# A change to a kernel

A Trainium2 kernel in raw Bass. Each change is traced through the code before it is run; then its result is given, and at the end why.

## The inputs

From the reference program:

~~~python
kernel_name = 'mk_flamingo_gated_d4_seqx_r4_de1ee5'
~~~

The reference program's inputs, by name, type and shape:

~~~text
x: float32 [8, 256, 256]
ctx_1024: float32 [8, 256, 256]
mask_Bx1xSxS2_ik1: int32 [8, 1, 256, 256]
g_xattn: float32 [4]
g_ffn: float32 [4]
L0_ffn_routing_token: float32 [256]
L0_ffn_light_gamma: float32 [256]
L0_ffn_light_w1: float32 [256, 128]
L0_ffn_light_b1: float32 [128]
L0_ffn_light_w2: float32 [128, 256]
L0_ffn_light_b2: float32 [256]
L0_ffn_heavy_gamma: float32 [256]
L0_ffn_heavy_w1: float32 [256, 1024]
L0_ffn_heavy_b1: float32 [1024]
L0_ffn_heavy_w2: float32 [1024, 256]
L0_ffn_heavy_b2: float32 [256]
L1_xattn_Wq: float32 [256, 256]
L1_xattn_bq: float32 [256]
L1_xattn_Wk: float32 [256, 256]
L1_xattn_bk: float32 [256]
L1_xattn_Wv: float32 [256, 256]
L1_xattn_bv: float32 [256]
L1_xattn_Wo: float32 [256, 256]
L1_xattn_bo: float32 [256]
L1_ffn_Wr: float32 [256, 8]
L1_ffn_W1: float32 [8, 256, 1024]
L1_ffn_b1: float32 [8, 1024]
L1_ffn_W2: float32 [8, 1024, 256]
L1_ffn_b2: float32 [8, 256]
L2_xattn_W_q: float32 [256, 256]
L2_xattn_W_k: float32 [256, 256]
L2_xattn_W_v: float32 [256, 256]
L2_xattn_W_o: float32 [256, 256]
L2_xattn_b_o: float32 [256]
L2_ffn_norm_weight: float32 [256]
L2_ffn_gate_w: float32 [8, 256]
L2_ffn_w1: float32 [8, 512, 256]
L2_ffn_b1: float32 [8, 512]
L2_ffn_w2: float32 [8, 256, 512]
L2_ffn_b2: float32 [8, 256]
L3_xattn_Wq: float32 [256, 256]
L3_xattn_bq: float32 [256]
L3_xattn_Wkv: float32 [256, 512]
L3_xattn_bkv: float32 [512]
L3_xattn_Wo: float32 [256, 256]
L3_xattn_bo: float32 [256]
L3_ffn_w1: float32 [1024, 256]
L3_ffn_conv_w: float32 [1024, 1, 3]
L3_ffn_conv_b: float32 [1024]
L3_ffn_w2: float32 [256, 1024]
~~~

## The kernel

This version passes the check below. Parts that the changes do not touch are left out, as marked.

~~~python
from contextlib import ExitStack
import numpy as np
import concourse.bass as bass
from concourse import mybir
F32 = mybir.dt.float32
F32R = mybir.dt.float32r
BF16 = mybir.dt.bfloat16
I32 = mybir.dt.int32
U32 = mybir.dt.uint32
ALU = mybir.AluOpType
ACT = mybir.ActivationFunctionType
AX = mybir.AxisListType
ds = bass.ds
P = 128
B, S, D = 8, 256, 256
HEADS, DH = 16, 16
T = B * S
TILES = T // P
KC = D // P
GROUPS = T // 512
PAIRS = HEADS // 2
STEPS = B * PAIRS
# ... lines 23 to 51 left out
OUT = {0: B, 1: B, 2: B, 3: B}
# ... lines 53 to 67 left out
def build(nc, io, upto=8):
    ctx = ExitStack()
    with ctx:
        def sb(name, shape, dt=F32, stack=ctx):
            return stack.enter_context(nc.sbuf_tensor(name, shape, dt))
        def sem(name, n=None):
            if n is None:
                return ctx.enter_context(nc.semaphore(name))
            return [ctx.enter_context(nc.semaphore(f"{name}{i}")) for i in range(n)]
# ... lines 77 to 137 left out
        xn2f = sb("xn2f", [P, 2, 4, D], F32, ft)
        f0 = ExitStack()
        w0h = sb("w0h", [P, W0], F32R, f0)
        w0l = sb("w0l", [P, W0], F32R, f0)
        x0h = sb("x0h", [P, KC, T], F32R, f0)
        x0l = sb("x0l", [P, KC, T], F32R, f0)
        h0f = sb("h0f", [P, 2, 512], F32, f0)
        h0h = sb("h0h", [P, 3, 512], F32R, f0)
        h0l = sb("h0l", [P, 3, 512], F32R, f0)
        b2b = sb("b2b", [P, 2, D], F32, f0)
        f0.close()
        f3 = ExitStack()
        nT = sb("nT", [P, KC, T], BF16, f3)
        bcast = sb("bcast", [P, GROUPS, 512], F32, f3)
        hid = sb("hid", [P, 2, NJ3, 512], F32, f3)
        act3 = sb("act3", [P, 2, NJ3, 512], F32, f3)
        n2 = sb("n2", [P, NJ3, 512], BF16, f3)
        q3g = sb("q3g", [P, 2, 4, 4], F32, f3)
        amx = sb("amx", [P, 512], F32, f3)
        f3.close()
        ft.close()
        ws.close()
        fs = ExitStack()
        weights = sb("weights", [P, 3, 2, RING], F32R, fs)
        xn2 = sb("xn2", [P, 2, 4, D], F32, fs)
        rs = ExitStack()
        lgT = sb("lgT", [8, 512], F32, rs)
        rs.close()
        xg = sb("xg", [P, 2, D], F32, fs)
        xh = sb("xh", [P, 2, KC, P], F32R, fs)
        xl = sb("xl", [P, 2, KC, P], F32R, fs)
        hn = sb("hn", [P, 8 * P], F32, fs)
        hh = sb("hh", [P, 8, P], F32R, fs)
        hl = sb("hl", [P, 8, P], F32R, fs)
        bb = sb("bb", [P, 3 * BIAS], F32, fs)
        tile_of = sb("tile_of", [P, 2, TILES], F32, fs)
        row_of = sb("row_of", [P, 2, TILES], F32, fs)
        ids = sb("ids", [P, 2 * TILES, 2 * AHEAD], BF16, fs)
        idx = sb("idx", [P, NT], U32, fs)
        late = sb("late", [P, NT - 4 * AHEAD, D], F32, fs)
        fs.close()
        in_row = wide[:, 2048:4096].bitcast(BF16).rearrange("p (j n) -> p j n", n=P)
        def tile_in(i, p):
            if isinstance(i, int) and 2 <= i < AHEAD:
                return wide[:, T - (AHEAD - i) * D:T - (AHEAD - i - 1) * D]
            return xg[:, p]
        def home(i):
            flat = lambda x: x.rearrange("p a t d -> p (a t d)")
            where = (wide[:, 2048:4096], flat(xng[:]), flat(xn2[:]), late[:].rearrange("p i d -> p (i d)"))[i // AHEAD - 1]
            return where[:, i % AHEAD * D:(i % AHEAD + 1) * D]
        rest = NT - AHEAD
        ids_late = hn[:].bitcast(BF16)[:, 0:4 * TILES * rest].rearrange("p (j n) -> p j n", n=2 * rest)
        lgs, mx8, ix8 = (hn[:, r * P:(r + 1) * P].bitcast(F32 if r < 2 else U32).rearrange("p (t e) -> p t e", e=8)
                         for r in range(3))
        def place(e):
            return (e + 1) % 3
        def w_hi(e):
            return weights[:, place(e), 0]
        def w_lo(e):
            return weights[:, place(e), 1]
        def w_raw(e):
            return wslot[:, e] if e < 2 else w_lo(e).bitcast(F32)
        w1q = wslot[:, 0, 2048:2048 + KC * H3 // 2].bitcast(BF16).rearrange("p (c h) -> p c h", c=KC)
        w2q = wslot[:, 1, 2048:2048 + NJ3 * D // 2].bitcast(BF16).rearrange("p (j d) -> p j d", d=D)
        diag = lambda j, tap: wslot[:, (3 * j + tap) // 8, 3072 + (3 * j + tap) % 8 * P:3072 + ((3 * j + tap) % 8 + 1) * P]
        yg = wslots.rearrange("p (r d) -> p r d", d=D)
        stage_i = wproj[:].rearrange("p w c n -> p (w c n)").bitcast(I32).rearrange("p (b m n) -> p b m n", b=2, m=2)
        mask_b = wslots[:, 4096:8192].bitcast(BF16).rearrange("p (b m n) -> p b m n", b=B, m=2)
        v_in = wslots[:, 0:4096].rearrange("p (t d) -> p t d", d=D)
        probs2 = xng[:].rearrange("p a t d -> p (a t d)").rearrange("p (n q) -> p n q", q=512)
        size = wide[:].rearrange("p (c t) -> p c t", t=512)
        def probs_at(t, h):
            return probs[:, 2 * (t % 2) + h, :] if t % 4 < 2 else probs2[:, 2 * (t % 2) + h, :]
        def biases(l, e):
            return bb[:, place(e) * BIAS:place(e) * BIAS + D + NJ[l] * P]
        def ctx_at(g):
            return xnT[:, :, g * 512:(g + 1) * 512]
        xt = nc.dram_tensor("x_tokens", (T, D), F32, kind="Internal").ap()
        ys = nc.dram_tensor("ys_sorted", (NT * P, D), F32, kind="Internal").ap()
        parts = nc.dram_tensor("qk_parts", (2, 2, 2 * DH, PAIRS, T), F32, kind="Internal").ap()
        PS = ctx.enter_context(nc.psum_tensor("PS", [P, 8, 512], F32))
        const_in, later_in = sem("const_in"), sem("later_in")
        x_in = sem("x_in", GROUPS)
        v0_in = sem("v0_in")
        consts = sem("consts")
        padded = sem("padded")
        gates = sem("gates")
        U = 2 * LAYERS
        ln_s, ln_v, ln_a, ln_x = sem("ln_s"), sem("ln_v", U), sem("ln_a"), sem("ln_x")
        xn_ready, xT_mm, xT_done = sem("xn_ready"), sem("xT_mm"), sem("xT_done")
        wproj_in, ctx_in = sem("wproj_in"), sem("ctx_in", GROUPS)
        k_mm, v_mm, q_mm = sem("k_mm"), sem("v_mm"), sem("q_mm")
        khi_done, klo_done = sem("khi_done"), sem("klo_done")
        qhi_done, qlo_done, v_done = sem("qhi_done"), sem("qlo_done"), sem("v_done")
        k_out, q_out = sem("k_out", 2), sem("q_out", 2)
        stack_in = sem("stack_in", SLOTS)
        mt_done, row_in = sem("mt_done"), sem("row_in", 4)
        nat_mm, max_done = sem("nat_mm"), sem("max_done")
        maxT_mm = sem("maxT_mm")
        sc_mm, exp_done = sem("sc_mm"), sem("exp_done")
        pv_mm, pv_done = sem("pv_mm"), sem("pv_done")
        oT_mm, rc_done, o_done = sem("oT_mm"), sem("rc_done"), sem("o_done")
        mask_in, mask_done = sem("mask_in", 2), sem("mask_done")
        oTr_mm, oTr_done = sem("oTr_mm"), sem("oTr_done")
        wo_mm, xo_done = sem("wo_mm"), sem("xo_done", LAYERS)
        lg_mm, lg_done, lgn_mm, route_e = sem("lg_mm"), sem("lg_done"), sem("lgn_mm"), sem("route_e")
        route_v = [None] + sem("route_v", 2)
        w0_in, w_in, wg_in = sem("w0_in"), sem("w_in", 2), sem("wg_in")
        h_mm, h_done = {0: sem("h0_mm"), 3: sem("h3_mm")}, {0: sem("h0_done"), 3: sem("h3_done")}
        x0l_done, w0_scaled, w0h_done, w0l_done = sem("x0l_done"), sem("w0_scaled"), sem("w0h_done"), sem("w0l_done")
        h0h_done, h0l_done = sem("h0h_done"), sem("h0l_done")
        y_mm, y_done = {0: sem("y0_mm"), 3: sem("y3_mm")}, sem("y_done", LAYERS)
        bias_in, pos_mm, placed, tables = sem("bias_in"), sem("pos_mm"), sem("placed"), sem("tables")
        pre_done, split_hi, split_done, late_in = sem("pre_done"), sem("split_hi"), sem("split_done"), sem("late_in", 3)
        xt_out, hot_done, idx_mm, idx_done, xq_in = sem("xt_out"), sem("hot_done"), sem("idx_mm"), sem("idx_done"), sem("xq_in", 2 + (AHEAD - 2) // 2)
        xg_in, xg_mm, xh_done, xl_done = sem("xg_in", 2), sem("xg_mm"), sem("xh_done"), sem("xl_done")
        e_done, hid_mm, gelu_done = sem("e_done"), sem("hid_mm"), sem("gelu_done")
        ht_mm, hh_done, hl_done = sem("ht_mm"), sem("hh_done"), sem("hl_done")
        tiles_done, yo_done, ys_out, yg_in = sem("tiles_done"), sem("yo_done"), sem("ys_out", 2), sem("yg_in", 8)
        bias_scaled, bias_added = sem("bias_scaled"), sem("bias_added")
        q3_mm, q3_v, q3_p = sem("q3_mm"), sem("q3_v"), sem("q3_p")
        row_mm, bc_done, tap_done, cv_v, cv_done = sem("row_mm"), sem("bc_done"), sem("tap_done"), sem("cv_v"), sem("cv_done")
        diag_done, cv_mm = sem("diag_done"), sem("cv_mm")
        amx_mm, hrow_mm, q3_rows = sem("amx_mm"), sem("hrow_mm"), sem("q3_rows")
        silu_done, n2_done = sem("silu_done"), sem("n2_done")
        out_done = sem("out_done")
        lo_l = [l for l in range(LAYERS) if 2 * l < upto]
        ffn = lambda l: 2 * l + 1 < upto
        def ln_ready(l, u):
            if u == 0:
                return x_in[GROUPS - 1], 16
            if u % 2:
                return xo_done[l], OUT[l]
            return y_done[l - 1], FED[l - 1]
        def xT_bank(u, g):
            if u in HALVES:
                return (4, 6, 0, 2)[g]
            return 2 * g if u == 0 else 2 * (g % 2) if u != 2 else 0
        def q_bank(l, g):
            return 4 if g % 2 else 6
        def stored(out, l, g):
            n = GROUPS * l + g
            return out[n % 2], 32 * (n // 2 + 1)
        def rows_of(n, r, g):
            return parts[n][:, DH * r:DH * r + DH].rearrange("h d c t -> (d c) h t")[:, :, g * 512:(g + 1) * 512]
        def hid_bank(p):
            return 6 if p else 1
        def fed(l):
            return (yo_done, NT * l) if l in (1, 2) else (y_done[l], FED[l])
        def added(k):
            return k // 4 * 4 + (1, 3, 2, 4)[k % 4]
        def xn_slot(u, g):
            if u % 2 and g >= 2:
                return (xn2 if u in (3, 5) else xn2f)[:, g - 2]
            return xng[:, g % 2]
        block = ctx.enter_context(nc.Block())
        @block.sync
        def _(sp):
            def load_ctx(g):
                sp.dma_start(ctx_at(g), io["ctxT"][:, g * 512:(g + 1) * 512].rearrange("(c p) t -> p c t", p=P)
                             ).then_inc(ctx_in[g], 16)
            for g in range(GROUPS):
                sp.dma_start(x_res[:, 4 * g:4 * g + 4, :],
                             io["x"][g * 512:(g + 1) * 512, :].rearrange("(t p) d -> p t d", p=P)).then_inc(x_in[g], 16)
                if g == 0:
                    sp.dma_start(ident[:], io["ident"]).then_inc(const_in, 16)
                    sp.dma_start(cols[:], io["cols"]).then_inc(const_in, 16)
                load_ctx(g)
            def store_k(l, g):
                sp.wait_ge(khi_done, GROUPS * l + g + 1)
                sp.wait_ge(klo_done, GROUPS * l + g + 1)
                for r, part in enumerate((k_hi(g), k_lo(g))):
                    sp.dma_start(rows_of(1, r, g), part.bitcast(F32)).then_inc(k_out[g % 2], 16)
            def store_q(l, g):
                sp.wait_ge(qhi_done, GROUPS * l + g + 1)
                sp.wait_ge(qlo_done, GROUPS * l + g + 1)
                for r, part in enumerate((q_hi(g), q_lo(g))):
                    sp.dma_start(rows_of(0, r, g), part.bitcast(F32)).then_inc(q_out[g % 2], 16)
            def load_ternary():
                sp.wait_ge(y_done[2], 24)
                sp.dma_start(wslot[:, 0, 0:2048].rearrange("p (c h) -> p c h", c=KC),
                             io["W1_3"].rearrange("(c p) h -> p c h", p=P)).then_inc(w0_in, 16)
                sp.dma_start(wslot[:, 1, 0:2048].rearrange("p (j d) -> p j d", d=D),
                             io["W2_3"].rearrange("(j p) d -> p j d", p=P)).then_inc(w0_in, 16)
            def load_proj(l):
                sp.wait_ge(xo_done[l - 1], B)
                sp.dma_start(wproj[:], io[f"wproj_{l}"].rearrange("w (c p) n -> p w c n", p=P)
                             ).then_inc(wproj_in, 16)
                sp.dma_start(bob[:], io[f"bo_{l}"]).then_inc(wproj_in, 16)
            for l in lo_l:
                if l in (1, 2):
                    if l == 2:
                        sp.wait_ge(lg_mm, GROUPS)
                    sp.dma_start(wg[:], io[f"wg_{l}"].rearrange("(c p) e -> p c e", p=P)).then_inc(wg_in, 16)
                if l == 0:
                    def load_mask(b):
                        for m, name in enumerate(("mask", "maskT")):
                            sp.dma_start(stage_i[:, b % 2, m].rearrange("p (a n) -> p a n", a=2),
                                         io[name][b * S:(b + 1) * S, :].rearrange("(a p) n -> p a n", p=P)
                                         ).then_inc(mask_in[b % 2], 16)
# ... lines 338 to 348 stand in the diff
                    for g in range(GROUPS):
                        store_q(l, g)
                else:
                    for g in range(GROUPS):
                        store_k(l, g)
                    if l == 3:
                        load_ternary()
# ... lines 356 to 362 stand in the diff
                    sp.wait_ge(v_done, GROUPS)
                    sp.dma_start(wslots[:, 0:KC * NJ[0] * P].rearrange("p (c h) -> p c h", c=KC),
                                 io["W1_0"].rearrange("(c p) h -> p c h", p=P)).then_inc(w0_in, 16)
                    sp.wait_ge(sc_mm, 2 * PAIRS)
                    sp.dma_start(wslots[:, KC * NJ[0] * P:W0].rearrange("p (j d) -> p j d", d=D),
                                 io["W2_0"].rearrange("(j p) d -> p j d", p=P)).then_inc(w0_in, 16)
                    sp.dma_start(ys[2 * T:], io["ctx"][0:NT * P - 2 * T, :]).then_inc(later_in, 16)
                    sp.dma_start(tri[:], io["tri"]).then_inc(later_in, 16)
                    sp.dma_start(iotas[:], io["iotas"]).then_inc(later_in, 16)
                if not ffn(l):
                    continue
                if l == 0:
                    sp.wait_ge(xo_done[0], B)
                    sp.dma_start(b2b[:], io["b2_0"]).then_inc(later_in, 16)
                    for g in range(GROUPS):
                        load_ctx(g)
                    load_proj(1)
                if l in (1, 2):
                    sp.wait_ge(xo_done[l], B)
                    for g in range(GROUPS):
                        sp.wait_ge(xn_ready, GROUPS * (2 * l + 1) + g + 1)
                        sp.dma_start(xt[g * 512:(g + 1) * 512, :].rearrange("(t p) d -> p t d", p=P), xn_slot(2 * l + 1, g)
                                     ).then_inc(xt_out, 16)
                    n0 = NT * (l - 1)
                    def load_tile(i, p):
                        sp.wait_ge(xg_mm, n0 + i - AHEAD + 1 if i < AHEAD + 2 else n0 + i - 1)
                        sp.dma_start(xg[:, p], home(i)).then_inc(xg_in[p], 16)
                    def store_tile(i, p):
                        sp.wait_ge(yo_done, n0 + i + 1)
                        sp.dma_start(ys[P * i:P * (i + 1), :], yo[:, p]).then_inc(ys_out[p], 16)
                    for i in range(AHEAD - 3):
                        store_tile(i, i % 2)
                    for i in range(AHEAD, NT):
                        if i in LATE:
                            n = LATE.index(i)
                            sp.wait_ge(late_in[n], 16 * (LATE[n + 1] - i) * l)
                        load_tile(i, i % 2)
                        if 0 <= i - 2 * AHEAD - 2 < GROUPS:
                            load_ctx(i - 2 * AHEAD - 2)
                        store_tile(i - 3, (i - 3) % 2)
                    load_proj(l + 1)
                    for i in range(NT - 3, NT):
                        store_tile(i, i % 2)
            if upto == 8:
                for g in range(GROUPS):
                    sp.wait_ge(y_done[3], 4 * (g + 1))
                    sp.dma_start(io["out"].rearrange("(t p) d -> p t d", p=P)[:, 4 * g:4 * g + 4, :],
                                 x_res[:, 4 * g:4 * g + 4, :]).then_inc(out_done, 16)
                sp.wait_ge(out_done, 16 * GROUPS)
            else:
                if upto % 2:
                    sp.wait_ge(xo_done[upto // 2], OUT[upto // 2])
                else:
                    sp.wait_ge(*ln_ready(upto // 2, upto))
                sp.dma_start(io["out"].rearrange("(t p) d -> p t d", p=P), x_res[:]).then_inc(out_done, 16)
                sp.wait_ge(out_done, 16)
        @block.gpsimd
        def _(pool):
            nc.gpsimd.memset(zero[:], 0.0).then_inc(padded, 1)
            def pad_v():
                nc.gpsimd.memset(v_heads(0, TILES)[:, :, :, DH:DH + 1], 1.0).then_inc(padded, 1)
                nc.gpsimd.memset(vpad[:, :, HEADS * (DH + 1):], 0.0).then_inc(padded, 1)
            pad_v()
            def load_expert(l, e):
                slot, h = e % 2, NJ[l] * P
                nc.gpsimd.dma_start(w_raw(e)[:, 0:KC * h].rearrange("p (c h) -> p c h", c=KC),
                                    io[f"W1_{l}"][e * D:(e + 1) * D, :].rearrange("(c p) h -> p c h", p=P)
                                    ).then_inc(w_in[slot], 16)
                nc.gpsimd.dma_start(w_raw(e)[:, KC * h:2 * KC * h].rearrange("p (j d) -> p j d", d=D),
                                    io[f"W2_{l}"][e * h:(e + 1) * h, :].rearrange("(j p) d -> p j d", p=P)
                                    ).then_inc(w_in[slot], 16)
            def load_stack(l, b, at):
                of, h = (1, 0)[at // 2], at % 2
                if at == 0 and b >= SLOTS:
                    pool.wait_ge(sc_mm, 2 * STEPS * l + 2 * PAIRS * (b - SLOTS + 1))
                if at == 0 and b == SLOTS - 1:
                    for g in range(GROUPS):
                        pool.wait_ge(*stored(k_out, l, g))
                if at == 0 and b < SLOTS:
                    nc.gpsimd.dma_start(stack[MAXROW:MAXROW + 65:64, b % SLOTS, 1].rearrange("p c n -> p (c n)"),
                                        io["ones_rows"]).then_inc(stack_in[b % SLOTS], 16)
                pool.wait_ge(*stored((q_out, k_out)[of], l, b // 2))
                rows = lambda r, n: stack[64 * h + DH * r:64 * h + DH * (r + n), b % SLOTS, of]
                part = parts[of, h][:, :, b * S:(b + 1) * S]
                first, both = (0, 1) if of else (2, 0)
                nc.gpsimd.dma_start(rows(first, 1), part[0:DH]).then_inc(stack_in[b % SLOTS], 16)
                nc.gpsimd.dma_start(rows(both, 2), part).then_inc(stack_in[b % SLOTS], 16)
            def scale_bo(l):
                pool.wait_ge(wproj_in, PROJ_IN[l])
                pool.wait_ge(gates, 1)
                nc.gpsimd.tensor_scalar(bob[:], bob[:], tg[:, l:l + 1], None, ALU.mult).then_inc(bias_scaled, 1)
            def add_bo(l, b):
                if b == 0:
                    pool.wait_ge(bias_scaled, 2 + l)
                    pool.wait_ge(xn_ready, GROUPS * (2 * l + 1))
                x = x_res[:, 2 * b:2 * b + 2, :]
                nc.gpsimd.tensor_tensor(x, x, bob[:].unsqueeze(1).broadcast_to([P, 2, D]), ALU.add).then_inc(bias_added, 1)
            def put_rows(l, n):
                j, c, b = QUADS * l + n, 2 * n % PAIRS, 2 * n // PAIRS
                pool.wait_ge(mt_done, j + 1)
                nc.gpsimd.dma_start(stack[MAXROW:MAXROW + 65:64, b % SLOTS, 0, c:c + 2, :].rearrange("p c n -> p (c n)"),
                                    mt[:, j % 4, :]).then_inc(row_in[j % 4], 16)
            for l in lo_l:
                if l:
                    pool.wait_ge(*fed(l - 1))
                    pad_v()
                if l in (1, 2) and ffn(l):
                    if l == 1:
                        pool.wait_ge(y_mm[0], GROUPS * NJ[0])
                        pool.wait_ge(sc_mm, 2 * STEPS)
                    else:
                        pool.wait_ge(y_done[1], FED[1])
                    for e in range(2):
                        load_expert(l, e)
                if l == 0:
                    def make_mask(b):
                        pool.wait_ge(mask_in[b % 2], 32 * (b // 2 + 1))
# ... lines 480 to 487 stand in the diff
                    make_mask(0)
                    for at in range(4):
                        load_stack(0, 0, at)
                    make_mask(1)
                else:
                    for at in range(4):
                        load_stack(l, 0, at)
# ... lines 495 to 505 stand in the diff
                        add_bo(l, n - 4)
                    if (n + 7) // 4 < B:
                        load_stack(l, (n + 7) // 4, (n + 3) % 4)
                if l == 3 and ffn(3):
                    pool.wait_ge(o_done, QUADS * 4)
                    for j, c in enumerate(CONV_PE):
                        for tap in range(3):
                            nc.gpsimd.tensor_scalar(diag(j, tap), ident[:], col("conv_w", tap * NJ3 + c), None, ALU.mult
                                                    ).then_inc(diag_done, 1)
                if l == 0 and ffn(0):
                    pool.wait_ge(w0_in, 32)
                    w1 = wslots[:, 0:KC * NJ[0] * P].rearrange("p (c h) -> p c h", c=KC)
                    for c in range(KC):
                        nc.gpsimd.tensor_scalar(w1[:, c, 0:P], w1[:, c, 0:P], col("gamma_l", c), None, ALU.mult
                                                ).then_inc(w0_scaled, 1)
                        nc.gpsimd.tensor_scalar(w1[:, c, P:], w1[:, c, P:], col("gamma_h", c), None, ALU.mult
                                                ).then_inc(w0_scaled, 1)
                    for w in range(2):
                        pool.wait_ge(w0h_done, w + 1)
                        at = slice(w * W0 // 2, (w + 1) * W0 // 2)
                        nc.gpsimd.tensor_tensor(w0l[:, at], wslots[:, at], w0h[:, at].bitcast(F32), ALU.subtract
                                                ).then_inc(w0l_done, 1)
                    pool.wait_ge(later_in, 64)
                    nc.gpsimd.tensor_tensor(b2b[:, 0, :], b2b[:, 0, :], b2b[:, 1, :], ALU.add).then_inc(bias_scaled, 1)
                    pool.wait_ge(bias_scaled, 1)
                    nc.gpsimd.tensor_scalar(b2b[:, 0, :], b2b[:, 0, :], tg[:, 4:5], None, ALU.mult).then_inc(bias_scaled, 1)
                    pool.wait_ge(bias_scaled, 2)
                    pool.wait_ge(xn_ready, 2 * GROUPS)
                    for g in range(GROUPS):
                        x = x_res[:, 4 * g:4 * g + 4, :]
                        nc.gpsimd.tensor_tensor(x, x, b2b[:, 0, :].unsqueeze(1).broadcast_to([P, 4, D]), ALU.add
                                                ).then_inc(bias_added, 1)
                if l in (1, 2) and ffn(l):
                    n = 2 * KC * NJ[l] * P
                    def load_biases(e):
                        nc.gpsimd.dma_start(biases(l, e), io[f"b_{l}"][e * P:(e + 1) * P, :]).then_inc(bias_in, 16)
                    def split(e):
                        slot = e % 2
                        w, wh, wl = w_raw(e)[:, 0:n], w_hi(e)[:, 0:n], w_lo(e)[:, 0:n]
                        pool.wait_ge(w_in[slot], 32 * (EXPERTS // 2 * (l - 1) + e // 2 + 1))
                        nc.gpsimd.tensor_tensor(wh, w, zero[:].broadcast_to([P, n]), ALU.add).then_inc(split_hi, 1)
                        pool.wait_ge(split_hi, SPLITS * (l - 1) + 2 * CUTS + e - 1)
                        pool.wait_ge(bias_in, 16 * (EXPERTS * (l - 1) + e + 1))
                        nc.gpsimd.tensor_tensor(wl, w, wh.bitcast(F32), ALU.subtract).then_inc(split_done, 1)
                    def fetch(e):
                        if e == 2:
                            pool.wait_ge(split_done, EXPERTS * (l - 1) + 2)
                        else:
                            pool.wait_ge(tiles_done, pool.value_load(upto_e[0:1, e - 3:e - 2], min_val=1, max_val=2 * NT + 2))
                            nc.gpsimd.tensor_tensor(gone[:, 0:1], zero[:], zero[:], ALU.add)
                        load_expert(l, e)
                        if e > 2:
                            load_biases(e)
                    def gather(i, into):
                        return nc.gpsimd.indirect_dma_start(into, None, xt, bass.IndirectOffsetOnAxis(idx[:, i:i + 1], 0))
                    def gather_late(n):
                        for i in range(LATE[n], LATE[n + 1]):
                            gather(i, home(i)).then_inc(late_in[n], 16)
                    pool.wait_ge(xo_done[l], B)
                    for e in range(2):
                        load_biases(e)
                    pool.wait_ge(xt_out, 16 * GROUPS * l)
                    pool.wait_ge(idx_done, 2 * l - 1)
                    for i in range(AHEAD):
                        gather(i, tile_in(i, i % 2)).then_inc(xq_in[i if i < 2 else 1 + i // 2], 16)
                    pool.wait_ge(idx_done, 2 * l)
                    gather_late(0)
                    pool.wait_ge(tables, l)
                    pool.wait_ge(bias_in, 16 * (EXPERTS * (l - 1) + 2))
                    load_biases(2)
                    fetch(2)
                    for e in range(2, EXPERTS):
                        if e > 2:
                            fetch(e)
                        if e == 3:
                            gather_late(2)
                        split(e)
                        if e == 2:
                            gather_late(1)
                    pool.wait_ge(split_done, EXPERTS * l)
# ... lines 586 to 595 left out
        def _(pe):
# ... lines 597 to 692 left out
            def scores_nat(l, t):
# ... lines 694 to 699 left out
                if c == 0:
                    loads = sum(x % SLOTS == b % SLOTS for x in range(B)) * l + b // SLOTS + 1
# ... lines 702 to 735 left out
            def mask_key(t):
                if t % PAIRS == 0:
                    pe.wait_ge(mask_done, t // PAIRS + 1)
# ... lines 739 to 770 left out
            def out_transposes(l, b):
                b0, p = B * (l - 1) + b, b % 2
                pe.wait_ge(o_done, QUADS * l + QUADS // B * (b + 1))
# ... lines 774 to 780 left out
            def out_project(l, b):
                b0, p = B * (l - 1) + b, b % 2
# ... lines 783 to 1006 left out
            for l in lo_l:
# ... lines 1008 to 1010 left out
                if l:
                    out_transposes(l, 0)
                    for b in range(B):
                        if b + 1 < B:
# ... lines 1015 to 1023 left out
                if l in (1, 2):
# ... lines 1025 to 1029 left out
                    pe.wait_ge(xo_done[l], B)
# ... lines 1031 to 1038 left out
                if l:
                    pe.wait_ge(xo_done[l], B)
# ... lines 1041 to 1053 left out
        def _(act):
# ... lines 1055 to 1185 left out
            def take_oT(l, b):
                b0 = B * (l - 1) + b
# ... lines 1188 to 1325 left out
            for l in lo_l:
                project(l)
                attend(l)
                if l:
                    for b in range(B):
# ... lines 1331 to 1387 left out
        def _(dve):
# ... lines 1389 to 1547 left out
            def project(l):
                if l == 0:
                    for g in range(GROUPS + 2):
                        if g < GROUPS:
                            dve.wait_ge(x_in[g], 16)
# ... lines 1553 to 1582 left out
            def maximum(l, t, h):
# ... lines 1584 to 1589 left out
                if l == 0:
                    b = t // PAIRS
                    if t % PAIRS == 0:
                        dve.wait_ge(mask_done, b + 1)
# ... lines 1594 to 1634 left out
            def add_out(l, more):
                for b in range(B):
                    dve.wait_ge(wo_mm, B * (l - 1) + b + 1)
                    dve.wait_ge(bias_added, GROUPS + B * (l - 1) + b + 1)
# ... lines 1639 to 1657 left out
                dve.wait_ge(xo_done[l], B)
                for t in range(2):
                    stats(2 * l + 1, 2 * B - 2 + t)
# ... lines 1661 to 1691 left out
            def add_out0(b):
                dve.wait_ge(o_done, QUADS // B * b + QUADS // B)
# ... lines 1694 to 2010 left out
            for l in lo_l:
                project(l)
                attend(l)
                if l == 0:
                    add_out0(B - 1)
                    stats_out0(B - 1)
# ... lines 2017 to 2052 left out
def layout(a):
# ... lines 2054 to 2068 left out
        np.arange(P, dtype=np.float32).reshape(P, 1),
    ]
    ctx = a["ctx_1024"].reshape(T, D)
    mask = a["mask_Bx1xSxS2_ik1"].reshape(B, S, S)
    out = constants()
    out.update({
        "x": c(a["x"].reshape(T, D)), "ctx": c(ctx), "ctxT": c(ctx.T[by_row]),
# ... lines 2076 to 2094 left out
def kernel(**inputs):
# ... lines 2096 to 2099 left out
    io = {name: nc.dram_tensor(name + "_dram", a.shape, mybir.dt.from_np(a.dtype), kind="ExternalInput").ap()
          for name, a in arrays.items()}
    io["out"] = nc.dram_tensor("out_dram", (T, D), F32, kind="ExternalOutput").ap()
    build(nc, io)
    got = run_bass_kernel_spmd(nc, [{name + "_dram": a for name, a in arrays.items()}], core_ids=[0])
    return got.results[0]["out_dram"].reshape(B, S, D)
~~~

## The check

Each version is built for the chip and then run in the instruction-level simulator with its race detector on. The run must end, and the outputs must be finite and agree with the reference within bounds. A version can fail by a data race, a semaphore race, a deadlock, NaN or inf, wrong values, a read of memory that it has not written, or a refusal by the build. The simulator fills memory that was never written with NaN and refuses most reads of bytes that still belong to an earlier tile.

## Change 1, to the kernel above

~~~diff
--- before.py
+++ after.py
@@ -338,11 +338,20 @@
                     for b in range(2):
                         load_mask(b)
                 if l == 0:
+                    def load_v(g):
+                        sp.dma_start(v_in[:, 4 * g:4 * g + 4, :],
+                                     io["ctx"][g * 512:(g + 1) * 512, :].rearrange("(t p) d -> p t d", p=P)).then_inc(v0_in, 16)
                     for g in range(GROUPS):
+                        if g == 2:
+                            load_v(0)
+                            sp.wait_ge(mask_done, 1)
+                            load_mask(2)
                         store_k(0, g)
                         store_q(0, g)
-                        if g == 1:
-                            sp.dma_start(v_in, io["ctx"].rearrange("(t p) d -> p t d", p=P)).then_inc(v0_in, 16)
+                    sp.wait_ge(mask_done, 2)
+                    load_mask(3)
+                    for g in range(1, GROUPS):
+                        load_v(g)
                 elif l == 1:
                     for g in range(GROUPS):
                         store_k(l, g)
@@ -356,7 +365,7 @@
                     for g in range(GROUPS):
                         store_q(l, g)
                 if l == 0:
-                    for b in range(2, B):
+                    for b in range(4, B):
                         sp.wait_ge(mask_done, b - 1)
                         load_mask(b)
                 if l == 0:
@@ -480,8 +489,7 @@
                         nc.gpsimd.tensor_scalar(mask_b[:, b], stage_i[:, b % 2], 0.0, MASKED, ALU.is_equal, ALU.mult
                                                 ).then_inc(mask_done, 1)
                     def take_v(g):
-                        if g == 0:
-                            pool.wait_ge(v0_in, 16)
+                        pool.wait_ge(v0_in, 16 * (g + 1))
                         nc.gpsimd.tensor_copy(v_heads(4 * g, 4)[:, :, :, 0:DH],
                                               v_in[:, 4 * g:4 * g + 4, :].rearrange("p t (h d) -> p t h d", d=DH)
                                               ).then_inc(v_done, 1)
@@ -495,11 +503,11 @@
                 for at in range(3):
                     load_stack(l, 1, at)
                 for n in range(QUADS):
-                    if l == 0 and n % 2 == 1 and n // 2 + 2 < B:
-                        make_mask(n // 2 + 2)
                     put_rows(l, n)
-                    if l == 0 and n < GROUPS:
-                        take_v(n)
+                    if l == 0 and n % 5 == 0 and n // 5 < GROUPS:
+                        take_v(n // 5)
+                    if l == 0 and n % 3 == 1 and n // 3 + 2 < B:
+                        make_mask(n // 3 + 2)
                     if l and n == 3:
                         scale_bo(l)
                     if l and 4 <= n < 4 + B:
~~~

### Trace

1. The hunks, in order.
 - SP, l = 0: the single `v_in` DMA (after the group 1 stores, v0_in +16) becomes `load_v(g)`, four DMAs of v_in tiles 4g..4g+3, each +16 on the same v0_in. `load_v(0)` and `load_mask(2)` move to the start of trip g = 2, and `load_mask(3)` and `load_v(1..3)` follow the stores.
 - SP: the later mask loop starts at b = 4.
 - Pool: `take_v(g)` waits for v0_in 16*(g+1) instead of one wait for 16.
 - Pool loop: `put_rows` goes first, `take_v` runs at n = 0, 5, 10, 15, and `make_mask(n // 3 + 2)` at n = 1, 4, 7, 10, 13, 16.

2. Sizes. B = 8, T = 2048, TILES = 16, GROUPS = 4. `put_rows` uses `c = 2 * n % PAIRS` and `b = 2 * n // PAIRS` with PAIRS = 8, so there are four quads per batch. `v_in` is wslots columns 0 to 4095, 16 tiles of 256. load_v(0) covers columns 0 to 1023, load_v(1) 1024 to 2047, load_v(2) 2048 to 3071 and load_v(3) 3072 to 4095. Together they fill the same bytes as the old DMA, and the pieces are disjoint from each other and from `mask_b` at 4096 to 8191.

3. Is load_v(0) earlier than the old load, hitting an older user of wslots? The old DMA was issued after store_q(0, 1). The new one is issued at the top of trip g = 2, which is the same place in SP's order, and load_v(1..3) are later still. No earlier write arises.

4. Mask staging. `stage_i` has two slots. `load_mask(2)` writes slot 0 after `sp.wait_ge(mask_done, 1)`, so `make_mask(0)` has finished reading it. `load_mask(3)` writes slot 1 after mask_done 2. For b = 4 the wait is mask_done 3, meaning make_mask(2) is done. On mask_in[0] the loads are for b = 0, 2, 4, 6, and each is issued only after the previous make_mask passed its wait. Pool expects `32 * (b // 2 + 1)`: 32 for b = 0, 64 for b = 2, 128 for b = 6. The two DMAs of one mask share a semaphore, but only their total is awaited. Both the slots and the counts hold.

5. Can SP and Pool block each other? SP waits for mask_done 1 before the group 2 stores. Pool's `make_mask(0)` runs before its first `load_stack`, and masks 0 and 1 were loaded by SP earlier, so that wait ends. `make_mask(1)` comes after load_stack(0, 0, 0..3), which need `stored(..., 0, 0)`, i.e. the group 0 stores, already issued. At b = SLOTS - 1 load_stack also waits for k_out of all groups; should that be batch 1, it follows make_mask(1), and SP issues all four groups needing only mask_done 1. SP's wait for mask_done 2 stands after those stores. No cycle there.

6. The Pool loop. make_mask(2) at n = 1 needs load_mask(2), issued in trip g = 2. make_mask(3) at n = 4 needs load_mask(3). make_mask(4) at n = 7 needs load_mask(4), issued at mask_done 3. The last, make_mask(7), runs at n = 16, while batch 7 begins at quad 28. Mask 2 is made at n = 1 against quad 8. take_v(1) at n = 5 serves tiles of batches 2 and 3, quad 8 on; take_v(3) at n = 15 serves quad 24 on. How far PE looks ahead when it waits for v_done is in left-out lines. SP's `sp.wait_ge(v_done, GROUPS)` follows the mask loop and is met at n = 15, so W1_0 still overwrites v_in only after all four copies. The printed lines show no deadlock.

7. Now v0_in. The lines are `.then_inc(v0_in, 16)` in each of four DMAs, and `pool.wait_ge(v0_in, 16 * (g + 1))` with values 16, 32, 48, 64. Is DMA g the only thing that can bring the count to 16*(g + 1)? The closing SP lines are `for g in range(1, GROUPS): load_v(g)`, with nothing between the three issues. All three can be in flight at once.

8. By the Trainium skill's DMA page, a DMA's 16 increments come from up to 16 engines that finish independently, and completion is not FIFO per issuing engine. It warns of exactly this arithmetic: with two DMAs in flight on one semaphore, a wait for 16*(k+1) can pass before DMA k has landed, because DMA k+1's early completions fill the count.

9. Trip g = 1 by hand: take_v(1) waits for 32. Suppose load_v(0) gave 16, load_v(1) has 14 of its engines done, and load_v(2) has 2. The count is 32, Pool reads v_in tiles 4 to 7, and two engines of load_v(1) still have partitions to write. Trip g = 2 waits for 48 with load_v(3) in flight and has the same hole. Trip g = 3 waits for 64, the full total, and is sound.

10. Does some other wait order the issues against the consumption? load_v(1) is held by mask_done 2. make_mask(1) is on Pool before the QUADS loop, hence before take_v(0). So mask_done 2 says nothing about load_v(0) having been awaited, and even the wait for 16 can be met by a mixture of load_v(0) and load_v(1..3). load_mask's semaphores are different ones and SP never waits for v0_in. Nothing closes it.

11. Is such sharing accepted elsewhere here? Resolved from the printed code: `x_in` and `ctx_in` are lists of one semaphore per group, `late_in` is waited on at whole-batch totals, and before `load_biases(2)` Pool waits for bias_in of the first two. Intermediate counts with unordered later loads in flight are avoided there; v0_in now has them.

12. The remaining operands: `take_v` still copies SBUF to SBUF on Pool, and the DMA is a plain HWDGE load, 128 partitions to SBUF. Both are legal, and no new space is taken.

13. Weighing. Masks, slots, liveness and bytes close as far as printed. The fault is v0_in: the waits at 16, 32 and 48 can each be met by increments of different unordered DMAs. The possible stale read of v_in is the consequence, and the ambiguous semaphore wait is what comes first. The forecast is that the race detector reports a semaphore race on v0_in.

Verdict before the run: it fails with a semaphore race (chance of passing: 6 in 100).

### Result

The version failed with a semaphore race.

~~~text
SemaphoreRace: Pool (I-600) waits for semaphore $106 v0_in >= 16, which can be met by SP (I-82) (incremented it to 16) and also by SP (I-107) (incremented it to 64): on hardware the wait may pass after either.
~~~

## Trying a fix

Steps 7 to 10 found it: I-82 is `load_v(0)` reaching 16, I-107 is `load_v(3)` reaching 64, and Pool's I-600 is `take_v(0)`. Each later load must follow the earlier increments; an SP wait before each issue supplies that for every `take_v` without spending new semaphores.

~~~diff
--- before.py
+++ after.py
@@ -352,4 +352,5 @@
                     load_mask(3)
                     for g in range(1, GROUPS):
+                        sp.wait_ge(v0_in, 16 * g)
                         load_v(g)
                 elif l == 1:
~~~

SP waits for 16, 32 and 48, each the full total of the loads issued so far, so later increments come after those that Pool's wait counts. The final wait for 64 is the complete total. The new waits depend only on DMAs already issued, so they add no cycle. The remaining risk is an unprinted PE wait on `v_done` that the spread `take_v` calls meet too late; the printed lines show none, so a pass is likely. Chance of passing: 87 in 100.

The patched version passed the check.

The run confirms that the `v0_in` race is gone and that the spread `take_v` calls still end, in the simulator, not on a chip. The patch cures the fault but adds more order than needed: the four disjoint loads no longer overlap, and `load_mask(4)` onwards is issued only after `load_v(0)` to `load_v(2)` have landed. "Each later load must follow the earlier increments" is too strong: loads ordered after Pool's wait, or one semaphore per piece, would also do.

## Why change 1 failed

The deciding rule is the one step 8 takes from the Trainium skill's DMA page: only a semaphore's full total says that all the data landed, so a wait below the total needs the later increments ordered after it, or after the increments it counts. Before the change one DMA of 16 and one wait for 16 made the wait the full total.

A chip could be harmed: `take_v` could copy stale `v_in` partitions (not run).

The trace in hindsight. The trace's forecast was right. Steps 7 to 10 decided it, and they hold; step 10 already reached the wait for 16, which is the one the message names.

The result settles that the checker objects to intermediate counts met by unordered DMAs. Step 6 rested on left-out PE lines for `v_done`; the patched version keeps the same Pool loop order and ends, which settles the deadlock doubt in the simulator.

To carry over. When one DMA is split into several on the same semaphore, check that each wait below the total is passed, or the increments it counts have all arrived, before the first DMA that it does not count is issued; otherwise give each piece its own semaphore and wait for its full count.
